# A change to a kernel

A Trainium2 kernel in raw Bass. Each change is traced through the code before it is run; then its result is given, and at the end why.

## The inputs

The reference program's inputs, by name, type and shape:

~~~text
L0_attn_x: float32 [8, 256, 128]
L0_attn_Wq: float32 [512, 128]
L0_attn_Wk: float32 [512, 128]
L0_attn_Wv: float32 [1024, 128]
L0_attn_Wg: float32 [1024, 128]
L0_attn_Wo: float32 [128, 1024]
L0_attn_gn_weight: float32 [1024]
L0_attn_gn_bias: float32 [1024]
L0_ffn_ln1_g: float32 [128]
L0_ffn_ln1_b: float32 [128]
L0_ffn_w_qkv: float32 [128, 384]
L0_ffn_b_qkv: float32 [384]
L0_ffn_w_o: float32 [128, 128]
L0_ffn_b_o: float32 [128]
L0_ffn_ln2_g: float32 [128]
L0_ffn_ln2_b: float32 [128]
L0_ffn_gate_w: float32 [128, 8]
L0_ffn_gate_b: float32 [8]
L0_ffn_W1: float32 [8, 128, 512]
L0_ffn_b1: float32 [8, 512]
L0_ffn_W2: float32 [8, 512, 128]
L0_ffn_b2: float32 [8, 128]
~~~

## The kernel

This version passes the check below. Parts that the changes do not touch are left out, as marked.

~~~python
from contextlib import ExitStack
import numpy as np
import concourse.bass as bass
from concourse import mybir
F32 = mybir.dt.float32
F32R = mybir.dt.float32r
U32 = mybir.dt.uint32
ALU = mybir.AluOpType
ACT = mybir.ActivationFunctionType
AX = mybir.AxisListType
P = 128
SEQ = 256
D = 128
CT = 4
CH = CT * P
# ... lines 16 to 18 left out
GA = 4
E, FT = 8, 4
HR, DR = 8, 64
# ... lines 22 to 24 left out
        self.sem, self.per = sem, per
    def __call__(self, n, k):
        return n * self.per + k
def constants(NT):
# ... lines 29 to 31 left out
    cos = np.tile(np.cos(emb).T, (2, 1)).astype(np.float32)
    sin = np.tile(np.sin(emb).T * np.where(np.arange(DR) < DR // 2, -1.0, 1.0)[:, None], (2, 1)).astype(np.float32)
# ... lines 34 to 48 left out
    return {
        "c_ident": np.eye(P, dtype=np.float32), "c_cos": cos, "c_sin": sin,
        "c_decay": dec.astype(np.float32).reshape(P, HR * 3 * P),
        "c_iota": np.tile(np.arange(E, dtype=np.float32), (P, 1)), "c_mask": mask,
    }
def laid_out(w):
    def strips(v):
        v = v.reshape(-1, GA, 4, 1, DK)
        return np.concatenate([v, v, v, np.zeros_like(v)], 3).reshape(-1, GA * P)
    def tiles(v):
        return v.reshape(-1, P, v.shape[1]).transpose(2, 0, 1)
    qkv, bias = w["L0_ffn_w_qkv"], w["L0_ffn_b_qkv"]
    bqk = np.stack([strips(bias[k * D:(k + 1) * D]).reshape(GA, P).T for k in range(2)], 1)
    bqk[AUG::32, 1, :] = 1.0
    bql = np.zeros_like(bqk)
    for j in range(4):
# ... lines 65 to 78 stand in the diff
    x_d = a["L0_attn_x"]
    NTOK = x_d.shape[0] * x_d.shape[1]
    NT = NTOK // P
    NCH = NTOK // CH
    ctx = ExitStack()
    scope = [ctx]
    with ctx:
        def sb(name, shape, dt=F32):
            return scope[0].enter_context(nc.sbuf_tensor(name, shape, dt))
# ... lines 88 to 101 left out
        bv_bc = sb("bv_bc", [P, D])
        bo_bc = sb("bo_bc", [P, D])
        gb_bc = sb("gb_bc", [P, E])
        vec = sb("vec", [P, 52])
        ident = sb("ident", [P, P])
        cos = sb("cos", [P, SEQ])
        sin = sb("sin", [P, SEQ])
        decay = sb("decay", [P, HR, 3 * P])
# ... lines 110 to 116 stand in the diff
        vaug = sb("vaug", [P, CT, HA, 32])
        msp = sb("msp", [P, 2, 2, P])
        ln_t = sb("ln_t", [P, 6, CT])
        st = sb("st", [P, CT, 6])
        mv = sb("mv", [P, CT, 2])
        r1 = sb("r1", [P, CT])
        r12 = sb("r12", [P, CT])
# ... lines 124 to 129 stand in the diff
        hi = sb("hi", [P, 2, CH], F32R)
        qp = sb("qp", [P, GA, CH], F32R)
        kp = sb("kp", [P, GA, CH], F32R)
        qm = sb("qm", [P, 2, SEQ], F32R)
        pt = sb("pt", [P, 2, 2, 2 * SEQ])
        ou = sb("ou", [P, 2, SEQ])
        rec = sb("rec", [P, 2, 2, 4])
        o_tm = sb("o_tm", [P, CT, D])
        oT = sb("oT", [P, CH])
        x1 = sb("x1", [P, CT, D])
# ... lines 140 to 144 left out
        lg = sb("lg", [P, CT, E])
# ... lines 146 to 149 left out
        ev = sb("ev", [P, CT])
        den = sb("den", [P, CT])
        gw1 = sb("gw1", [P, CT])
        gw2 = sb("gw2", [P, CT])
# ... lines 154 to 181 stand in the diff
        w1_high = sg("w1_high", 0)
        w1_low = sg("w1_low", 0)
        f = {k: sg("f_" + k, v) for k, v in dict(
            stat=8, rstd=1, xn=4, z=4, xnb=1, hTp=1, hT=1, qkp=8, tqk=8, hi=8, pack=8, vps=1, vaug=1,
            s_ps=16, smax=16, mTp=8, qm=8, st_ps=16, pexp=16, pv=16, ou=8, oqp=8, rec=8, o_tm=8, oTp=1, oT=1,
            x1p=1, x1=1, stat2=8, rstd2=1, z2=4, h2Tp=1, h2n=1, h2h=1, h2l=1, lgp=1, lg=1, top=4, tix=4, dv=2, ev=1, gw=3, ewab=8,
            ewn=1, ew=1, ewTp=1, ewT=1, half=1, b2p=1, acc0=1, zps=32, hid=32, outp=8, tmp=8, acc=7, x_done=1, chain=6, chain2=1).items()}
# ... lines 189 to 203 stand in the diff
            if rnd == 0:
                eng.pre(e, n0, 0)
            eng.turn(e, n0 - 1, -1, False, True, False)
            eng.steps(e, n0, 0, False, True)
            eng.turn(e, n0, 0, True, True, False)
            with e.Fori(1, NCH - 1) as c:
                eng.steps(e, c + n0, c, True, True)
                eng.turn(e, c + n0, c, True, True, True)
            last = n0 + NCH - 1
# ... lines 213 to 224 left out
        def filler(first, on, do):
            piece = first
            def fill(many):
                nonlocal piece
                for _ in range(many if on else 0):
                    do(piece)
                    piece += 1
            return fill
        def score_banks(u, moe):
            return slice(0, 2) if moe or (u >= 2 and u % 2 == 0) else slice(6, 8)
        def hidden_bank(piece, alone):
# ... lines 236 to 244 stand in the diff
            for p in range(PROJ):
                eng.piece(e, 0, 0, 0, p, 2)
        def run_ret(e, eng):
            eng.steps(e, 0, range(2 * HR), False, True)
            with e.Fori(1, NCH - 1) as c:
                eng.steps(e, c, range(2 * HR), True, True)
            eng.steps(e, NCH - 1, range(2 * HR + LAG), True, False)
            for p in OUT:
                eng.piece(e, 2 * NCH - 1, NCH - 1, 1, p)
        def planned(e, eng, c, u, gap, before, after):
            for p in PLAN[u % HR][gap] if u < 2 * HR else ():
                half = u // HR
                if p < PROJ and (half == 0 or after):
                    eng.piece(e, 2 * c + 1 + half, c + half, 1 - half, p)
                if p >= PROJ and (half == 1 or before):
                    eng.piece(e, 2 * c - 1 + half, c - 1 + half, 1 - half, p)
        def on_way(u, before):
            return u < 2 * HR and (u >= 0 or before)
        def wait_earlier(e, sig, n, k):
# ... lines 264 to 269 stand in the diff
            for dst, src in (
                (ident[:], a["c_ident"]), (vec[:], a["vec"]), (wv[:], a["wv"]), (bqk[:], a["bqk"]), (bql[:], a["bql"]),
                (wqp[:].rearrange("p g j a k -> p (g j a k)"), a["wqp"]), (wkp[:].rearrange("p g j a k -> p (g j a k)"), a["wkp"]),
                (bv_bc[:], a["L0_ffn_b_qkv"][2 * D:3 * D].partition_broadcast(P)), (mask[:], a["c_mask"]),
            ):
                e.dma_start(dst, src).then_inc(ld["w"], 16)
            e.dma_start(x_sb[:, CT:, :], x_tok[:, CT:, :]).then_inc(ld["x"], 16)
            for dst, src in (
                (iota[:], a["c_iota"]), (wo[:], a["L0_ffn_w_o"]), (gate_w[:], a["L0_ffn_gate_w"]),
                (bo_bc[:], a["L0_ffn_b_o"].partition_broadcast(P)), (gb_bc[:], a["L0_ffn_gate_b"].partition_broadcast(P)),
                (b2[:], a["L0_ffn_b2"]),
            ):
                e.dma_start(dst, src).then_inc(ld["late"], 16)
# ... lines 283 to 293 stand in the diff
            e.wait_ge(stored, 16 * NCH)
        class PoolFfn:
            @staticmethod
            def pre(e, n, c):
                e.wait_ge(f["stat"].sem, f["stat"](n, 8))
                e.sem_inc(passed)
                e.tensor_scalar(ln_t[:, 0, :], mv[:, :, 1], 1.0, EPS, ALU.mult, ALU.add).then_inc(f["chain"].sem, 1)
# ... lines 301 to 305 left out
                e.tensor_tensor(ln_t[:, 1, :], r1[:], r1[:], ALU.mult).then_inc(f["chain"].sem, 1)
                e.wait_ge(f["chain"].sem, f["chain"](n, 3))
                e.sem_inc(passed)
                e.tensor_tensor(ln_t[:, 2, :], ln_t[:, 1, :], mv[:, :, 1], ALU.mult).then_inc(f["chain"].sem, 1)
                e.wait_ge(f["chain"].sem, f["chain"](n, 4))
                e.sem_inc(passed)
                e.tensor_scalar(ln_t[:, 3, :], ln_t[:, 2, :], 1.0, EPS, ALU.mult, ALU.add).then_inc(f["chain"].sem, 1)
# ... lines 313 to 317 left out
                e.tensor_tensor(r12[:], r1[:], ln_t[:, 4, :], ALU.mult).then_inc(f["rstd"].sem, 1)
            @staticmethod
            def turn(e, n, c, tail, head, moe):
                fill = filler(REST, moe, lambda piece: PoolFfn.piece(e, n - 1, c - 1, piece))
                fill(3)
                if tail:
                    e.wait_ge(f["stat2"].sem, f["stat2"](n, 8))
                    e.sem_inc(passed)
                    e.tensor_scalar(ln_t[:, 5, :], mv2[:, :, 1], 1.0, EPS, ALU.mult, ALU.add).then_inc(f["chain2"].sem, 1)
# ... lines 327 to 331 left out
            def piece(e, n, c, piece):
                if not finishes(piece):
                    return
                x = piece // 4 - 1
                e.wait_ge(f["tmp"].sem, f["tmp"](n, x + 1))
                before = f["acc"] if x else f["acc0"]
                e.wait_ge(before.sem, before(n, x or 1))
                e.sem_inc(passed)
                xc = x_flat[:, bass.ds(c * CH, CH)]
                e.tensor_tensor(xc, xc, tmp[:, x % 2, :], ALU.add).then_inc((f["acc"] if x < E - 1 else f["x_done"]).sem, 1)
            @staticmethod
            def steps(e, n, c, moe, ahead):
                fill = filler(0, moe, lambda piece: PoolFfn.piece(e, n - 1, c - 1, piece))
                fill(START + FILL)
                if not moe:
                    e.wait_ge(ld["late"], 16 * NLD_LATE)
                e.wait_ge(f["xn"].sem, f["xn"](n, 4))
                e.tensor_tensor(xn[:], xn[:], bo_bc[:].unsqueeze(1).broadcast_to([P, CT, D]), ALU.add).then_inc(f["xnb"].sem, 1)
                fill(4 * FILL)
                if ahead:
                    PoolFfn.pre(e, n + 1, c + 1)
                fill(3 * FILL)
# ... lines 354 to 357 left out
        class PoolRet:
            @staticmethod
            def norm(e, c):
                e.wait_ge(r["stat"].sem, r["stat"](c, 8))
                e.sem_inc(passed)
                e.tensor_scalar(ln_t[:, 0, :], mv[:, :, 1], 1.0, EPS, ALU.mult, ALU.add).then_inc(r["chain_z"].sem, 1)
                e.wait_ge(r["chain_z"].sem, r["chain_z"](c, 1))
                e.sem_inc(passed)
# ... lines 366 to 375 stand in the diff
                    b = u % 2
                    wait_earlier(e, r["oh"], 2 * c, 2 * u - 2)
                    e.wait_ge(r["omv"].sem, r["omv"](2 * c, 2 * u + 2))
                    e.sem_inc(passed)
                    e.tensor_scalar(ors[:, b, 0, :], omv[:, b, :, 1], 1.0, EPS, ALU.mult, ALU.add).then_inc(r["chain"].sem, 1)
                    e.wait_ge(r["chain"].sem, r["chain"](2 * c, u + 1))
                    e.sem_inc(passed)
                    e.tensor_tensor(ors[:, b, 1, :], ors[:, b, 0, :], mhalf[:, 0:2], ALU.pow).then_inc(r["ors"].sem, 1)
                def gate(u):
                    h, bb = u % HR, u // HR % 2
# ... lines 386 to 392 stand in the diff
                    planned(e, PoolRet, c, u, 0, before, after)
                    if on_way(u - 1, before):
                        group_rstd(u - 1)
                    planned(e, PoolRet, c, u, 1, before, after)
                    if u == 3 and after:
                        PoolRet.norm(e, c + 1)
                    if u == 3 and not after:
                        PoolFfn.pre(e, NCH, 0)
# ... lines 401 to 415 left out
        class DveFfn:
# ... lines 417 to 420 left out
            def rows(e, n, c):
                e.wait_ge(f["stat"].sem, f["stat"](n, 8))
                e.wait_ge(f["rstd"].sem, f["rstd"](n, 1))
                for t in range(CT):
                    e.tensor_scalar(z[:, t, :], x_flat[:, bass.ds((c * CT + t) * D, D)], mv[:, t, 0:1], r12[:, t:t + 1],
                                    ALU.subtract, ALU.mult).then_inc(f["z"].sem, 1)
# ... lines 427 to 431 left out
            def pack(e, n, i):
                e.wait_ge(f["hi"].sem, f["hi"](n, i + 1))
                e.wait_ge(f["tqk"].sem, f["tqk"](n, i + 1))
                e.scalar_tensor_tensor((kp if i % 2 else qp)[:, i // 2, :], hi[:, i % 2, :], mask[:, 1, i % 2:i % 2 + 1], tqk[:, i % 2, :],
                                       ALU.mult, ALU.add).then_inc(f["pack"].sem, 1)
            @staticmethod
            def value_rows(e, n, bank):
                e.wait_ge(f["vps"].sem, f["vps"](n, 1))
                e.tensor_tensor(vaug[:, :, :, 0:DK], ps[:, bank, :].rearrange("p (t h k) -> p t h k", t=CT, k=DK),
                                bv_bc[:].rearrange("p (h k) -> p h k", k=DK).unsqueeze(1).broadcast_to([P, CT, HA, DK]), ALU.add).then_inc(f["vaug"].sem, 1)
            @staticmethod
            def weigh(e, n, s):
                bb, g = divmod(s, GA)
# ... lines 445 to 448 left out
                e.tensor_tensor(o_tm[:, 2 * bb:2 * bb + 2, 32 * g:32 * g + 32].rearrange("p q (j k) -> p q j k", k=DK), o[:, :, :, 0:DK],
                                rec[:, s % 2, :, :].unsqueeze(3).broadcast_to([P, 2, 4, DK]), ALU.mult).then_inc(f["o_tm"].sem, 1)
# ... lines 451 to 456 left out
            def piece(e, n, piece):
                if not finishes(piece):
                    return
                x = piece // 4 - 1
                e.wait_ge(f["outp"].sem, f["outp"](n, x + 1))
                if x == 0:
                    e.wait_ge(f["ew"].sem, f["ew"](n, 1))
                if x:
                    e.wait_ge(f["acc"].sem, f["acc"](n, max(x - 1, 1)))
                e.tensor_tensor(tmp[:, x % 2, :].rearrange("p (t d) -> p t d", d=D), ps[:, 7, :].rearrange("p (t d) -> p t d", d=D),
                                ew[:, :, x:x + 1].broadcast_to([P, CT, D]), ALU.mult).then_inc(f["tmp"].sem, 1)
            @staticmethod
            def steps(e, n, c, moe, ahead):
# ... lines 470 to 480 left out
                for s in range(8):
                    bb, g = divmod(s, GA)
# ... lines 483 to 507 left out
            def turn(e, n, c, tail, head, moe):
# ... lines 509 to 541 left out
                    e.scalar_tensor_tensor(xc, x1c, 0.5, xc, ALU.mult, ALU.add).then_inc(f["half"].sem, 1)
# ... lines 543 to 549 left out
                    e.wait_ge(f["h2h"].sem, f["h2h"](n, 1))
                    e.tensor_tensor(h2l[:], h2n[:], h2h[:].bitcast(F32), ALU.subtract).then_inc(f["h2l"].sem, 1)
# ... lines 552 to 555 left out
                    e.wait_ge(f["half"].sem, f["half"](n, 1))
                    e.tensor_tensor(xc, xc, ps[:, 4, :], ALU.add).then_inc(f["acc0"].sem, 1)
                fill(PIECES - REST - 9)
                if tail:
# ... lines 560 to 562 left out
                        e.wait_ge(f["tmp"].sem, f["tmp"](n - 1, E))
                        e.sem_inc(passed)
                    e.tensor_copy(ew[:], ewn[:]).then_inc(f["ew"].sem, 1)
            @staticmethod
            def residual(e, n, c):
                for t in range(CT):
                    e.tensor_scalar(xn[:, t, :], x_flat[:, bass.ds((c * CT + t) * D, D)], mv[:, t, 0:1], r1[:, t:t + 1], ALU.subtract, ALU.mult).then_inc(f["xn"].sem, 1)
            @staticmethod
            def choose(e, n):
                e.wait_ge(ld["late"], 16 * NLD_LATE)
                e.wait_ge(f["lgp"].sem, f["lgp"](n, 1))
                e.tensor_tensor(lg[:], ps[:, 4, 0:CT * E].rearrange("p (t x) -> p t x", x=E), gb_bc[:].unsqueeze(1).broadcast_to([P, CT, E]), ALU.add).then_inc(f["lg"].sem, 1)
# ... lines 575 to 585 left out
            def route(e, n):
                e.wait_ge(f["ev"].sem, f["ev"](n, 1))
                e.tensor_scalar(den[:], ev[:], 2.0, 2.0, ALU.mult, ALU.add).then_inc(f["gw"].sem, 1)
# ... lines 589 to 591 left out
                e.tensor_tensor(gw2[:], ev[:], gw1[:], ALU.mult).then_inc(f["gw"].sem, 1)
                e.wait_ge(f["gw"].sem, f["gw"](n, 3))
                e.wait_ge(f["dv"].sem, f["dv"](n, 2))
                for t in range(CT):
                    e.tensor_scalar(ew_a[:, t, :], iota[:], tif[:, t, 0:1], gw1[:, t:t + 1], ALU.is_equal, ALU.mult).then_inc(f["ewab"].sem, 1)
                    e.tensor_scalar(ew_b[:, t, :], iota[:], tif[:, t, 1:2], gw2[:, t:t + 1], ALU.is_equal, ALU.mult).then_inc(f["ewab"].sem, 1)
                e.wait_ge(f["ewab"].sem, f["ewab"](n, 8))
                e.tensor_tensor(ewn[:], ew_a[:], ew_b[:], ALU.add).then_inc(f["ewn"].sem, 1)
# ... lines 600 to 603 left out
        class DveRet:
# ... lines 605 to 610 left out
            def rows(e, c):
                e.wait_ge(r["stat"].sem, r["stat"](c, 8))
                e.wait_ge(r["rstd"].sem, r["rstd"](c, 1))
                for t in range(CT):
                    e.tensor_scalar(z[:, t, :], x_flat[:, bass.ds((c * CT + t) * D, D)], mv[:, t, 0:1], r1[:, t:t + 1],
                                    ALU.subtract, ALU.mult).then_inc(r["z"].sem, 1)
            @staticmethod
            def norm(e, c):
                DveRet.stats(e, c)
                DveRet.rows(e, c)
            @staticmethod
            def piece(e, s, c, bb, p, base=6):
# ... lines 623 to 638 stand in the diff
                    xs = x_flat[:, bass.ds(s * (SEQ // P * D), SEQ // P * D)]
                    e.scalar_tensor_tensor(xs, ps[:, 5, 0:SEQ // P * D], 0.5, xs, ALU.mult, ALU.add).then_inc(r["x_done"].sem, 1)
            @staticmethod
            def steps(e, c, steps, before, after):
                def decayed(u):
                    e.wait_ge(r["scp"].sem, r["scp"](2 * c, u + 1))
                    wait_earlier(e, r["op"], 2 * c, u - 1)
                    e.tensor_tensor(sc[:, u % 2, :], ps[:, u % 2, 0:3 * P], decay[:, u % HR, :], ALU.mult).then_inc(r["sc"].sem, 1)
                def group_stats(u):
# ... lines 648 to 650 left out
                    for q in range(2):
                        e.bn_stats(ost[:, b, q, :], ps[:, 2 + b, q * P:(q + 1) * P]).then_inc(r["ost"].sem, 1)
                    for q in range(2):
                        e.wait_ge(r["ost"].sem, r["ost"](2 * c, 2 * u + q + 1))
                        e.sem_inc(passed)
                        e.bn_aggr(omv[:, b, q, :], ost[:, b, q, :]).then_inc(r["omv"].sem, 1)
                def group_shift(u):
                    b = u % 2
                    e.wait_ge(r["ors"].sem, r["ors"](2 * c, u + 1))
                    e.scalar_tensor_tensor(ors[:, b, 2, :], omv[:, b, :, 0], -1.0, ors[:, b, 1, :], ALU.mult, ALU.mult).then_inc(r["shift"].sem, 1)
# ... lines 661 to 679 left out
        def _(e):
            e.wait_ge(ld["x0"], 16)
            run(e, DveFfn, DveRet)
        class ActFfn:
# ... lines 684 to 687 left out
            def evac_out(e, n, s):
# ... lines 689 to 691 left out
                e.activation(ou[:, s % 2, :], ps[:, 4, 0:SEQ], ACT.Identity).then_inc(f["ou"].sem, 1)
# ... lines 693 to 700 left out
                e.activation(hid[:, x % 2, k, :], ps[:, hidden_bank(piece, alone), :], ACT.Relu, bias=vec[:, B1 + piece:B1 + piece + 1]).then_inc(f["hid"].sem, 1)
            @staticmethod
            def steps(e, n, c, moe, ahead):
                fill = filler(0, moe, lambda piece: ActFfn.hidden(e, n - 1, piece))
                def grown(u):
                    e.wait_ge(f["st_ps"].sem, f["st_ps"](n, u + 1))
                    if u >= 2:
                        e.wait_ge(f["pv"].sem, f["pv"](n, u - 1))
                    e.activation(pt[:, u % 2, :, :], ps[:, 2:4, :], ACT.Exp, scale=float(DK) ** -0.5).then_inc(f["pexp"].sem, 1)
                fill(START)
                for s in range(8):
                    fill(1)
                    grown(2 * s)
                    if s:
                        ActFfn.evac_out(e, n, s - 1)
                    fill(1)
                    grown(2 * s + 1)
                    fill(FILL - 2)
                    if not moe and n == 0:
                        e.wait_ge(ld["moe"], 16 * NLD_MOE)
                        e.activation(w1h[:, s, :], w1_in[:, s * FT * P:(s + 1) * FT * P], ACT.Identity).then_inc(w1_high.sem, 1)
                ActFfn.evac_out(e, n, 7)
            @staticmethod
            def turn(e, n, c, tail, head, moe):
                fill = filler(REST, moe, lambda piece: ActFfn.hidden(e, n - 1, piece))
                def query_key(*groups):
                    for i in groups if head else ():
                        e.wait_ge(f["qkp"].sem, f["qkp"](n + 1, i + 1))
                        if i >= 2:
                            e.wait_ge(f["pack"].sem, f["pack"](n + 1, i - 1))
                        e.activation(hi[:, i % 2, :], ps[:, i % 4, :], ACT.Identity, bias=bqk[:, i % 2, i // 2:i // 2 + 1]).then_inc(f["hi"].sem, 1)
                        e.activation(tqk[:, i % 2, :], ps[:, i % 4, :], ACT.Identity, scale=mask[:, 0, i % 2:i % 2 + 1], bias=bql[:, i % 2, i // 2:i // 2 + 1]).then_inc(f["tqk"].sem, 1)
                if not tail:
                    e.wait_ge(ld["w"], 16 * NLD_W)
                if head:
                    e.wait_ge(f["hTp"].sem, f["hTp"](n + 1, 1))
                    e.activation(hT[:], ps[:, 3, :], ACT.Identity, scale=vec[:, G1:G1 + 1], bias=vec[:, L1B:L1B + 1]).then_inc(f["hT"].sem, 1)
                fill(1)
                if tail:
                    e.wait_ge(f["oTp"].sem, f["oTp"](n, 1))
                    e.activation(oT[:], ps[:, 5, :], ACT.Identity).then_inc(f["oT"].sem, 1)
# ... lines 742 to 745 left out
                if tail:
                    e.wait_ge(f["h2Tp"].sem, f["h2Tp"](n, 1))
                    e.activation(h2n[:], ps[:, 5, :], ACT.Identity, scale=vec[:, G2:G2 + 1], bias=vec[:, L2B:L2B + 1]).then_inc(f["h2n"].sem, 1)
# ... lines 749 to 754 left out
                if tail:
                    e.wait_ge(f["h2n"].sem, f["h2n"](n, 1))
                    e.activation(h2h[:], h2n[:], ACT.Identity).then_inc(f["h2h"].sem, 1)
                query_key(5, 6, 7)
                if tail:
                    e.wait_ge(f["ewTp"].sem, f["ewTp"](n, 1))
                    e.activation(ewT[:], ps[0:E, 5, :], ACT.Identity).then_inc(f["ewT"].sem, 1)
# ... lines 762 to 765 left out
        class ActRet:
            @staticmethod
            def norm(e, c):
                pass
            @staticmethod
            def piece(e, s, c, bb, p, base=6):
                bank = ps[:, base + p % 2, :]
# ... lines 773 to 784 stand in the diff
            @staticmethod
            def steps(e, c, steps, before, after):
                def normed(u):
                    b = u % 2
                    e.wait_ge(r["shift"].sem, r["shift"](2 * c, u + 1))
                    wait_earlier(e, r["ohTp"], 2 * c, u - 1)
                    for q in range(2):
                        e.activation(oh[:, b, q, :], ps[:, 2 + b, q * P:(q + 1) * P], ACT.Identity, scale=ors[:, b, 1, q:q + 1],
                                     bias=ors[:, b, 2, q:q + 1]).then_inc(r["oh"].sem, 1)
                def affine(u):
                    h = u % HR
                    e.wait_ge(r["ohTp"].sem, r["ohTp"](2 * c, u + 1))
                    wait_earlier(e, r["yT"], 2 * c, u - 1)
                    e.activation(on[:, u % 2, :], ps[:, 4, 0:SEQ], ACT.Identity, scale=vec[:, GNW + h:GNW + h + 1],
                                 bias=vec[:, GNB + h:GNB + h + 1]).then_inc(r["on"].sem, 1)
                for u in steps:
                    planned(e, ActRet, c, u, 0, before, after)
                    if on_way(u - 2, before):
                        normed(u - 2)
                    if on_way(u - 3, before):
                        affine(u - 3)
                    planned(e, ActRet, c, u, 1, before, after)
# ... lines 807 to 809 left out
        def transposes(e, dst, src, sig):
            for t in range(CT):
                last = e.transpose(dst(t), src(t), ident[:])
            last.then_inc(sig.sem, 1)
        class PeFfn:
# ... lines 815 to 818 left out
            def query_key(e, n, i):
# ... lines 820 to 822 left out
                e.matmul(ps[:, i % 4, :], wp, hT[:], start=True, stop=True).then_inc(f["qkp"].sem, 1)
            @staticmethod
            def value_rows(e, n, bank):
                for t in range(CT):
                    last = e.matmul(ps[:, bank, t * D:(t + 1) * D], hT[:, t * P:(t + 1) * P], wv[:], start=True, stop=True)
                last.then_inc(f["vps"].sem, 1)
            @staticmethod
            def scores(e, n, s, pr, moe):
                bb, g = divmod(s, GA)
                lo = bb * SEQ
# ... lines 833 to 841 left out
                bank = ps[:, score_banks(u, moe), :]
                for q in range(2):
                    for jj in range(2):
                        j = 32 * (2 * pr + jj)
                        last = e.matmul(bank[:, jj, q * SEQ:(q + 1) * SEQ], qp[j:j + 32, g, lo + q * P:lo + (q + 1) * P],
# ... lines 847 to 849 left out
            def scores_t(e, n, s, pr):
                bb, g = divmod(s, GA)
                lo = bb * SEQ
# ... lines 853 to 859 left out
                for q in range(2):
                    for jj in range(2):
                        j = 32 * (2 * pr + jj)
                        last = e.matmul(ps[:, 2 + jj, q * SEQ:(q + 1) * SEQ], kp[j:j + 32, g, lo + q * P:lo + (q + 1) * P],
# ... lines 864 to 866 left out
            def values(e, n, s, pr):
                bb, g = divmod(s, GA)
# ... lines 869 to 874 left out
                for jj in range(2):
                    j = 2 * pr + jj
                    for k in range(2):
                        last = e.matmul(ps[32 * j:32 * j + 32, 4, 0:SEQ], vaug[:, 2 * bb + k, 4 * g + j, :], pt[:, u % 2, jj, k * SEQ:(k + 1) * SEQ],
# ... lines 879 to 881 left out
            def out_t(e, n, s):
# ... lines 883 to 885 left out
                for q in range(2):
                    last = e.transpose(ps[:, 5, q * P:(q + 1) * P], ou[:, s % 2, q * P:(q + 1) * P], ident[:])
                last.then_inc(f["oqp"].sem, 1)
            @staticmethod
            def expert_piece(e, n, piece, alone=False):
                x, k = divmod(piece, 4)
                if x < E:
                    if piece == 0:
                        e.wait_ge(f["h2l"].sem, f["h2l"](n, 1))
# ... lines 895 to 897 left out
                        e.wait_ge(f["hid"].sem, f["hid"](n, piece + 1 - held))
                    parts = ((w1h, h2h), (w1l, h2h), (w1h, h2l))
                    for i, (w, h) in enumerate(parts):
                        last = e.matmul(ps[:, hidden_bank(piece, alone), :], w[:, x, k * P:(k + 1) * P], h[:], start=(i == 0), stop=(i == 2))
                    last.then_inc(f["zps"].sem, 1)
                if x:
                    if k == 0:
                        e.wait_ge(f["hid"].sem, f["hid"](n, FT * x))
                        if x >= 2:
                            e.wait_ge(f["tmp"].sem, f["tmp"](n, x - 1))
                        else:
                            e.wait_ge(f["ew"].sem, f["ew"](n, 1))
                    for i in range(FT):
                        last = e.matmul(ps[:, 7, k * D:(k + 1) * D], hid[:, (x - 1) % 2, i, k * P:(k + 1) * P], w2[:, x - 1, i, :],
# ... lines 912 to 915 left out
            def steps(e, n, c, moe, ahead):
                fill = filler(0, moe, lambda piece: PeFfn.expert_piece(e, n - 1, piece))
                PeFfn.scores(e, n, 0, 0, moe)
                fill(1)
                if not moe:
                    PeFfn.query_key(e, n, 4)
                    PeFfn.query_key(e, n, 5)
                PeFfn.scores(e, n, 0, 1, moe)
                fill(START - 1)
                if not moe:
                    PeFfn.query_key(e, n, 6)
                    PeFfn.query_key(e, n, 7)
                    PeFfn.value_rows(e, n, 4)
                for s in range(8):
                    e.wait_ge(f["smax"].sem, f["smax"](n, 2 * s + 2))
                    if s >= 2:
                        e.wait_ge(f["o_tm"].sem, f["o_tm"](n, s - 1))
                    for q in range(2):
                        last = e.transpose(ps[:, 5, q * P:(q + 1) * P], msp[:, s % 2, q, :], ident[:])
                    last.then_inc(f["mTp"].sem, 1)
                    if s < 7:
                        PeFfn.scores(e, n, s + 1, 0, moe)
                    fill(1)
                    PeFfn.scores_t(e, n, s, 0)
                    if s:
                        PeFfn.values(e, n, s - 1, 1)
                    if s < 7:
                        PeFfn.scores(e, n, s + 1, 1, moe)
                    fill(1)
                    PeFfn.scores_t(e, n, s, 1)
                    fill(FILL - 3)
                    if s:
                        PeFfn.out_t(e, n, s - 1)
                    PeFfn.values(e, n, s, 0)
                    fill(1)
                PeFfn.values(e, n, 7, 1)
            @staticmethod
            def turn(e, n, c, tail, head, moe):
# ... lines 954 to 975 left out
                if tail:
                    e.wait_ge(ld["late"], 16 * NLD_LATE)
                    e.wait_ge(f["oT"].sem, f["oT"](n, 1))
                    for t in range(CT):
                        last = e.matmul(ps[:, 4, t * D:(t + 1) * D], oT[:, t * P:(t + 1) * P], wo[:], start=True, stop=True)
                    last.then_inc(f["x1p"].sem, 1)
# ... lines 982 to 991 left out
                if tail:
                    e.wait_ge(f["h2n"].sem, f["h2n"](n, 1))
                    for t in range(CT):
                        last = e.matmul(ps[:, 4, t * E:(t + 1) * E], h2n[:, t * P:(t + 1) * P], gate_w[:], start=True, stop=True)
                    last.then_inc(f["lgp"].sem, 1)
# ... lines 997 to 1002 left out
                if tail:
                    e.wait_ge(f["ewn"].sem, f["ewn"](n, 1))
                    for t in range(CT):
                        last = e.transpose(ps[0:E, 5, t * P:(t + 1) * P], ewn[:, t, :], ident[:])
                    last.then_inc(f["ewTp"].sem, 1)
                fill(1)
                if tail:
                    e.wait_ge(f["ewT"].sem, f["ewT"](n, 1))
                    for t in range(CT):
                        last = e.matmul(ps[:, 4, t * D:(t + 1) * D], ewT[:, t * P:(t + 1) * P], b2[:], start=True, stop=True)
                    last.then_inc(f["b2p"].sem, 1)
# ... lines 1014 to 1018 left out
        class PeRet:
            @staticmethod
            def norm(e, c):
# ... lines 1022 to 1033 stand in the diff
                    t = p - OUT[0]
                    e.wait_ge(r["yT"].sem, r["yT"](s, 8))
                    wait_earlier(e, r["x_done"], s, 0)
                    for h in range(HR):
                        last = e.matmul(ps[:, 5, t * D:(t + 1) * D], yT[:, bb, h, t * P:(t + 1) * P], rwo[:, h, :], start=(h == 0), stop=(h == HR - 1))
                    if t == 1:
                        last.then_inc(r["wop"].sem, 1)
                    return
                bank = ps[:, base + p % 2, :]
                if p >= 3:
                    PeRet.released(e, s, p - 2)
                elif p and not (isinstance(s, int) and s == 0):
                    PeRet.released(e, s - 1, p + PROJ - 3)
                    if isinstance(s, int) and s == 1:
                        e.wait_ge(f["tmp"].sem, NCH * E)
                if p == 0:
                    e.wait_ge(ld["r"], 16 * NLD_R)
                    e.wait_ge(r["z"].sem, r["z"](c, 4))
                    wait_earlier(e, r["x_done"], s, -2)
# ... lines 1053 to 1072 stand in the diff
                def scores(u):
# ... lines 1074 to 1083 stand in the diff
                    e.wait_ge(r["sc"].sem, r["sc"](2 * c, u + 1))
                    if h == 0:
                        e.wait_ge(r["vr"].sem, r["vr"](2 * c, 4 * (u // HR) + 4))
                    wait_earlier(e, r["oh"], 2 * c, 2 * u - 2)
                    v = [vr[:, bb, k, h * P:(h + 1) * P] for k in range(2)]
                    e.matmul(ps[:, 2 + b, 0:P], sc[:, b, 0:P], v[0], start=True, stop=True)
                    e.matmul(ps[:, 2 + b, P:2 * P], sc[:, b, P:2 * P], v[0], start=True, stop=False)
                    e.matmul(ps[:, 2 + b, P:2 * P], sc[:, b, 2 * P:3 * P], v[1], start=False, stop=True).then_inc(r["op"].sem, 1)
                def normed_t(u):
                    e.wait_ge(r["oh"].sem, r["oh"](2 * c, 2 * u + 2))
                    wait_earlier(e, r["on"], 2 * c, u)
                    for q in range(2):
                        last = e.transpose(ps[:, 4, q * P:(q + 1) * P], oh[:, u % 2, q, :], ident[:])
                    last.then_inc(r["ohTp"].sem, 1)
                for u in steps:
                    if on_way(u, before):
                        scores(u)
                    planned(e, PeRet, c, u, 0, before, after)
                    if on_way(u - 1, before):
                        values(u - 1)
                    if on_way(u - 3, before):
                        normed_t(u - 3)
                    planned(e, PeRet, c, u, 1, before, after)
# ... lines 1107 to 1122 left out
~~~

## The check

Each version is built for the chip and then run in the instruction-level simulator with its race detector on. The run must end, and the outputs must be finite and agree with the reference within bounds. A version can fail by a data race, a semaphore race, a deadlock, NaN or inf, wrong values, a read of memory that it has not written, or a refusal by the build. The simulator fills memory that was never written with NaN and refuses most reads of bytes that still belong to an earlier tile.

## Change 1, to the kernel above

~~~diff
--- before.py
+++ after.py
@@ -65,14 +65,13 @@
         for k, row in enumerate((32 * j + 16, 32 * j + 8)):
             bql[row:row + DK, k] = bqk[row:row + DK, k]
     qk = np.concatenate([w["L0_attn_Wq"], w["L0_attn_Wk"]], 0)
-    swapped = qk.reshape(-1, 2, DR // 2, D)[:, ::-1].reshape(qk.shape)
     gn = [w["L0_attn_gn_" + k].reshape(HR, P).T for k in ("weight", "bias")]
     ln = [w["L0_ffn_" + k][:, None] for k in ("ln1_g", "ln1_b", "ln2_g", "ln2_b")]
     return {
         "wqp": strips(qkv[:, 0:D]), "wkp": strips(qkv[:, D:2 * D]), "wv": qkv[:, 2 * D:], "bqk": bqk, "bql": bql,
         "vec": np.concatenate([w["L0_ffn_b1"].reshape(E * FT, P).T] + gn + ln, 1),
         "w1": w["L0_ffn_W1"].transpose(1, 0, 2), "w2": w["L0_ffn_W2"].reshape(E, FT, P, D).transpose(2, 0, 1, 3),
-        "rw": tiles(np.concatenate([qk, w["L0_attn_Wv"], w["L0_attn_Wg"]], 0)), "rrot": tiles(swapped),
+        "rw": tiles(np.concatenate([qk, w["L0_attn_Wv"], w["L0_attn_Wg"]], 0)),
         "rwo": w["L0_attn_Wo"].reshape(D, HR, P).transpose(2, 1, 0),
     }
 def build(nc, a, out):
@@ -110,7 +109,6 @@
         iota = sb("iota", [P, E])
         mask = sb("mask", [P, 2, 2])
         rw = sb("rw", [P, 24, P])
-        rrot = sb("rrot", [P, 8, P])
         rwo = sb("rwo", [P, HR, D])
         mhalf = sb("mhalf", [P, CT])
         B1, GNW, GNB, G1, L1B, G2, L2B = 0, 32, 40, 48, 49, 50, 51
@@ -124,6 +122,11 @@
         z = sb("z", [P, CT, D])
         ffn_only = ExitStack()
         scope[0] = ffn_only
+        h2h = sb("h2h", [P, CH], F32R)
+        h2l = sb("h2l", [P, CH], F32R)
+        hid = sb("hid", [P, 2, FT, CH])
+        tmp = sb("tmp", [P, 2, CH])
+        ew = sb("ew", [P, CT, E])
         xn = sb("xn", [P, CT, D])
         hT = sb("hT", [P, CH])
         tqk = sb("tqk", [P, 2, CH])
@@ -154,28 +157,22 @@
         ew_a = sb("ew_a", [P, CT, E])
         ew_b = sb("ew_b", [P, CT, E])
         ewn = sb("ewn", [P, CT, E])
-        ew = sb("ew", [P, CT, E])
-        h2h = sb("h2h", [P, CH], F32R)
-        h2l = sb("h2l", [P, CH], F32R)
-        hid = sb("hid", [P, 2, FT, CH])
-        tmp = sb("tmp", [P, 2, CH])
         ffn_only.close()
         scope[0] = ctx
-        zT = sb("zT", [P, SEQ])
-        ra = sb("ra", [P, 2, SEQ])
-        rb = sb("rb", [P, 2, SEQ])
-        th = sb("th", [P, 2, 2 * SEQ])
-        qr = sb("qr", [P, 2, 4, SEQ])
-        kr = sb("kr", [P, 2, 4, SEQ])
-        vr = sb("vr", [P, 2, 2, HR * P])
-        sgT = sb("sgT", [P, 2, HR, SEQ])
+        yT = sb("yT", [P, 2, HR, SEQ])
         sc = sb("sc", [P, 2, 3 * P])
         ost = sb("ost", [P, 2, 2, 6])
         omv = sb("omv", [P, 2, 2, 2])
         ors = sb("ors", [P, 2, 3, 2])
         oh = sb("oh", [P, 2, 2, P])
         on = sb("on", [P, 2, SEQ])
-        yT = sb("yT", [P, 2, HR, SEQ])
+        sg1 = sb("sg1", [P, HR, SEQ])
+        zT = sb("zT", [P, SEQ])
+        th = sb("th", [P, 2, 2 * SEQ])
+        qkr = [sb("qr", [P, 2, 4, SEQ]), sb("kr", [P, 2, 4, SEQ])]
+        swap = sb("swap", [P, 2, 4, SEQ])
+        vr = sb("vr", [P, 2, 2, HR * P])
+        sgT = [sb("sg0", [P, HR, SEQ]), sg1]
         ps = ctx.enter_context(nc.psum_tensor("ps", [P, 8, 512], F32))
         ld = {k: ctx.enter_context(nc.semaphore("ld_" + k)) for k in ("x0", "x", "w", "late", "moe", "r")}
         zeroed = sg("zeroed", 0)
@@ -189,15 +186,16 @@
         r = {k: sg("r_" + k, v) for k, v in dict(
             stat=8, rstd=1, z=4, chain_z=1).items()}
         r.update({k: sg("r_" + k, v) for k, v in dict(
-            zTp=1, zT=1, qkp=8, rab=16, rot=8, vp=4, vr=4, gp=4, th=4, sgT=4, scp=8, sc=8, op=8, ost=16, omv=16,
+            zTp=1, zT=1, qkp=4, qk=4, swap_q=64, swap_k=64, swap_sin=2, cos=2, rot=2, vp=4, vr=4, gp=4, th=4, sgT=4, scp=8, sc=8, op=8, ost=16, omv=16,
             chain=8, ors=8, shift=8, oh=16, ohTp=8, on=8, yT=8, wop=1, x_done=1).items()})
+        swapped = r["swap_q"], r["swap_k"]
         stored = ctx.enter_context(nc.semaphore("stored"))
         passed = ctx.enter_context(nc.semaphore("passed"))
         x_flat = x_sb[:].rearrange("p n d -> p (n d)")
         x_tok = x_d.rearrange("b (t p) d -> p (b t) d", p=P)
         w1_in = hid[:].rearrange("p b k t -> p (b k t)")
         out_tok = out.rearrange("b (t p) d -> p (b t) d", p=P)
-        NLD_W, NLD_LATE, NLD_MOE, NLD_R = 9, 6, 2, 6
+        NLD_W, NLD_LATE, NLD_MOE, NLD_R = 9, 6, 2, 5
         block = ctx.enter_context(nc.Block())
         def run_ffn(e, eng, rnd):
             n0 = rnd * NCH
@@ -236,9 +234,10 @@
             return 0 if alone and piece % 2 else 6
         def finishes(piece):
             return piece >= 4 and piece % 4 == 3
-        PROJ, OUT = 17, (17, 18)
+        PROJ, OUT = 13, (13, 14)
         PLAN = (((0,), (1,)), ((2,), (3,)), ((4,), (5,)), ((6,), (7,)),
-                ((8,), (OUT[0],)), ((9, 10), (OUT[1],)), ((11, 12), (13,)), ((14, 15), (16,)))
+                ((8,), (OUT[0],)), ((9,), (OUT[1],)), ((10,), (11,)), ((12,), ()))
+        TURNED = (6, 8)
         LAG = 4
         def start_ret(e, eng):
             eng.norm(e, 0)
@@ -264,6 +263,24 @@
             count = sig(n, k)
             if not (isinstance(count, int) and count <= 0):
                 e.wait_ge(sig.sem, count)
+        class SpRet:
+            @staticmethod
+            def norm(e, c):
+                pass
+            @staticmethod
+            def piece(e, s, c, bb, p, base=6):
+                if p in (2, 4):
+                    b = p // 2 - 1
+                    e.wait_ge(r["qk"].sem, r["qk"](s, p))
+                    wait_earlier(e, r["rot"], s, b - 1)
+                    for i in range(4):
+                        lo, other = i * DR // 2, (i ^ 1) * DR // 2
+                        e.dma_start(swap[lo:lo + DR // 2, b, :, :], qkr[b][other:other + DR // 2, bb, :, :]).then_inc(swapped[b].sem, 16)
+            @staticmethod
+            def steps(e, c, steps, before, after):
+                for u in steps:
+                    for gap in range(2):
+                        planned(e, SpRet, c, u, gap, before, after)
         @block.sync
         def _(e):
             e.dma_start(x_sb[:, 0:CT, :], x_tok[:, 0:CT, :]).then_inc(ld["x0"], 16)
@@ -283,11 +300,12 @@
             e.dma_start(w1_in, a["w1"].rearrange("p x f -> p (x f)")).then_inc(ld["moe"], 16)
             e.dma_start(w2[:], a["w2"]).then_inc(ld["moe"], 16)
             e.dma_start(rw[:], a["rw"]).then_inc(ld["r"], 16)
-            e.dma_start(rrot[:], a["rrot"]).then_inc(ld["r"], 16)
             e.dma_start(rwo[:], a["rwo"]).then_inc(ld["r"], 16)
             e.dma_start(decay[:], a["c_decay"].rearrange("p (h k) -> p h k", h=HR)).then_inc(ld["r"], 16)
             e.dma_start(cos[:], a["c_cos"]).then_inc(ld["r"], 16)
             e.dma_start(sin[:], a["c_sin"]).then_inc(ld["r"], 16)
+            start_ret(e, SpRet)
+            run_ret(e, SpRet)
             with e.Fori(0, NCH) as c:
                 e.wait_ge(f["x_done"].sem, f["x_done"](c + NCH, 1))
                 e.dma_start(out_tok[:, bass.ds(c * CT, CT), :], x_sb[:, bass.ds(c * CT, CT), :]).then_inc(stored, 16)
@@ -366,10 +384,10 @@
                 e.tensor_tensor(r1[:], ln_t[:, 0, :], mhalf[:], ALU.pow).then_inc(r["rstd"].sem, 1)
             @staticmethod
             def piece(e, s, c, bb, p, base=6):
-                if 1 <= p <= 8:
-                    i = p - 1
-                    e.wait_ge(r["rab"].sem, r["rab"](s, 2 * i + 2))
-                    e.tensor_tensor((kr if i % 2 else qr)[:, bb, i // 2, :], ra[:, i % 2, :], rb[:, i % 2, :], ALU.add).then_inc(r["rot"].sem, 1)
+                if p in TURNED:
+                    b = TURNED.index(p)
+                    e.wait_ge(swapped[b].sem, swapped[b](s, 64))
+                    e.tensor_tensor(qkr[b][:, bb, :, :], qkr[b][:, bb, :, :], cos[:].unsqueeze(1).broadcast_to([P, 4, SEQ]), ALU.mult).then_inc(r["cos"].sem, 1)
             @staticmethod
             def steps(e, c, steps, before, after):
                 def group_rstd(u):
@@ -386,7 +404,7 @@
                     e.wait_ge(r["on"].sem, r["on"](2 * c, u + 1))
                     if h == 0:
                         e.wait_ge(r["sgT"].sem, r["sgT"](2 * c, 4 * (u // HR) + 4))
-                    e.tensor_tensor(yT[:, bb, h, :], on[:, u % 2, :], sgT[:, bb, h, :], ALU.mult).then_inc(r["yT"].sem, 1)
+                    e.tensor_tensor(yT[:, bb, h, :], on[:, u % 2, :], sgT[bb][:, h, :], ALU.mult).then_inc(r["yT"].sem, 1)
                 for u in steps:
                     if on_way(u - 4, before):
                         gate(u - 4)
@@ -623,16 +641,17 @@
                 bank = ps[:, base + p % 2, :]
                 if p == 0:
                     e.wait_ge(ld["r"], 16 * NLD_R)
-                if 1 <= p <= 8:
-                    i = p - 1
-                    for k, (table, dst) in enumerate(((cos, ra), (sin, rb))):
-                        e.wait_ge(r["qkp"].sem, r["qkp"](s, i + 1))
-                        wait_earlier(e, r["rot"], s, i - 1)
-                        e.tensor_tensor(dst[:, i % 2, :], bank[:, k * SEQ:(k + 1) * SEQ], table[:], ALU.mult).then_inc(r["rab"].sem, 1)
-                if 13 <= p <= 16:
-                    i = p - 13
+                if p in TURNED:
+                    b = TURNED.index(p)
+                    e.wait_ge(swapped[b].sem, swapped[b](s, 64))
+                    e.tensor_tensor(swap[:, b, :, :], swap[:, b, :, :], sin[:].unsqueeze(1).broadcast_to([P, 4, SEQ]), ALU.mult).then_inc(r["swap_sin"].sem, 1)
+                    e.wait_ge(r["swap_sin"].sem, r["swap_sin"](s, b + 1))
+                    e.wait_ge(r["cos"].sem, r["cos"](s, b + 1))
+                    e.tensor_tensor(qkr[b][:, bb, :, :], qkr[b][:, bb, :, :], swap[:, b, :, :], ALU.add).then_inc(r["rot"].sem, 1)
+                if 9 <= p <= 12:
+                    i = p - 9
                     e.wait_ge(r["th"].sem, r["th"](s, i + 1))
-                    e.scalar_tensor_tensor(sgT[:, bb, 2 * i:2 * i + 2, :], th[:, i % 2, :].rearrange("p (h t) -> p h t", h=2), 1.0,
+                    e.scalar_tensor_tensor(sgT[bb][:, 2 * i:2 * i + 2, :], th[:, i % 2, :].rearrange("p (h t) -> p h t", h=2), 1.0,
                                            bank.rearrange("p (h t) -> p h t", h=2), ALU.add, ALU.mult).then_inc(r["sgT"].sem, 1)
                 if p == OUT[1]:
                     e.wait_ge(r["wop"].sem, r["wop"](s, 1))
@@ -773,12 +792,16 @@
                 if p == 0:
                     e.wait_ge(r["zTp"].sem, r["zTp"](s, 1))
                     e.activation(zT[:], ps[:, 5, 0:SEQ], ACT.Identity).then_inc(r["zT"].sem, 1)
+                if 1 <= p <= 4:
+                    b, i = divmod(p - 1, 2)
+                    e.wait_ge(r["qkp"].sem, r["qkp"](s, p))
+                    e.activation(qkr[b][:, bb, 2 * i:2 * i + 2, :], bank.rearrange("p (h t) -> p h t", h=2), ACT.Identity).then_inc(r["qk"].sem, 1)
+                if 5 <= p <= 8:
+                    i = p - 5
+                    e.wait_ge(r["vp"].sem, r["vp"](s, i + 1))
+                    e.activation(vr[:, bb, i // 2, (i % 2) * 512:(i % 2 + 1) * 512], bank, ACT.Identity).then_inc(r["vr"].sem, 1)
                 if 9 <= p <= 12:
                     i = p - 9
-                    e.wait_ge(r["vp"].sem, r["vp"](s, i + 1))
-                    e.activation(vr[:, bb, i // 2, (i % 2) * 512:(i % 2 + 1) * 512], bank, ACT.Identity).then_inc(r["vr"].sem, 1)
-                if 13 <= p <= 16:
-                    i = p - 13
                     e.wait_ge(r["gp"].sem, r["gp"](s, i + 1))
                     wait_earlier(e, r["sgT"], s, i - 1)
                     e.activation(th[:, i % 2, :], bank, ACT.Tanh, scale=0.5).then_inc(r["th"].sem, 1)
@@ -1022,12 +1045,12 @@
                 pass
             @staticmethod
             def released(e, s, p):
-                if p <= 8:
-                    e.wait_ge(r["rab"].sem, r["rab"](s, 2 * p))
-                elif p <= 12:
-                    e.wait_ge(r["vr"].sem, r["vr"](s, p - 8))
+                if p <= 4:
+                    e.wait_ge(r["qk"].sem, r["qk"](s, p))
+                elif p <= 8:
+                    e.wait_ge(r["vr"].sem, r["vr"](s, p - 4))
                 else:
-                    e.wait_ge(r["sgT"].sem, r["sgT"](s, p - 12))
+                    e.wait_ge(r["sgT"].sem, r["sgT"](s, p - 8))
             @staticmethod
             def piece(e, s, c, bb, p, base=6):
                 if p in OUT:
@@ -1053,20 +1076,19 @@
                     for t in range(2):
                         last = e.transpose(ps[:, 5, t * P:(t + 1) * P], z[:, 2 * bb + t, :], ident[:])
                     last.then_inc(r["zTp"].sem, 1)
-                elif p <= 8:
+                elif p <= 4:
                     if p == 1:
                         e.wait_ge(r["zT"].sem, r["zT"](s, 1))
-                    i = p - 1
-                    for k, w in enumerate((rw, rrot)):
-                        last = e.matmul(bank[:, k * SEQ:(k + 1) * SEQ], w[:, i // 2 + 4 * (i % 2), :], zT[:], start=True, stop=True)
+                    for k in range(2):
+                        last = e.matmul(bank[:, k * SEQ:(k + 1) * SEQ], rw[:, 2 * (p - 1) + k, :], zT[:], start=True, stop=True)
                     last.then_inc(r["qkp"].sem, 1)
-                elif p <= 12:
-                    t, half = divmod(p - 9, 2)
+                elif p <= 8:
+                    t, half = divmod(p - 5, 2)
                     w = rw[:, 8 + 4 * half:12 + 4 * half, :].rearrange("p k o -> p (k o)")
                     e.matmul(bank, zT[:, t * P:(t + 1) * P], w, start=True, stop=True).then_inc(r["vp"].sem, 1)
                 else:
                     for k in range(2):
-                        last = e.matmul(bank[:, k * SEQ:(k + 1) * SEQ], rw[:, 16 + 2 * (p - 13) + k, :], zT[:], start=True, stop=True)
+                        last = e.matmul(bank[:, k * SEQ:(k + 1) * SEQ], rw[:, 16 + 2 * (p - 9) + k, :], zT[:], start=True, stop=True)
                     last.then_inc(r["gp"].sem, 1)
             @staticmethod
             def steps(e, c, steps, before, after):
@@ -1074,10 +1096,10 @@
                     h, bb = u % HR, u // HR % 2
                     j, hp = 64 * (h % 2), h // 2
                     if h == 0:
-                        e.wait_ge(r["rot"].sem, r["rot"](2 * c, 8 * (u // HR) + 8))
+                        e.wait_ge(r["rot"].sem, r["rot"](2 * c, 2 * (u // HR) + 2))
                     wait_earlier(e, r["sc"], 2 * c, u - 1)
-                    e.matmul(ps[:, u % 2, 0:SEQ], kr[j:j + DR, bb, hp, 0:P], qr[j:j + DR, bb, hp, :], start=True, stop=True)
-                    e.matmul(ps[:, u % 2, SEQ:SEQ + P], kr[j:j + DR, bb, hp, P:SEQ], qr[j:j + DR, bb, hp, P:SEQ],
+                    e.matmul(ps[:, u % 2, 0:SEQ], qkr[1][j:j + DR, bb, hp, 0:P], qkr[0][j:j + DR, bb, hp, :], start=True, stop=True)
+                    e.matmul(ps[:, u % 2, SEQ:SEQ + P], qkr[1][j:j + DR, bb, hp, P:SEQ], qkr[0][j:j + DR, bb, hp, P:SEQ],
                              start=True, stop=True).then_inc(r["scp"].sem, 1)
                 def values(u):
                     h, bb, b = u % HR, u // HR % 2, u % 2
~~~

### Trace

1. The diff, hunk by hunk.
- `laid_out` drops `swapped` and the `rrot` array; `build` drops the `rrot` buffer.
- `h2h, h2l, hid, tmp, ew` move to the front of the `ffn_only` region.
- The retention buffers laid over that region are reordered: `yT, sc, ost, omv, ors, oh, on, sg1, zT, th, qr, kr, swap, vr, sg0`; `ra`, `rb` go.
- Semaphores: `rab` goes, `qkp` is 4 per step, `rot` 2; `qk, swap_q, swap_k, swap_sin, cos` are new. `NLD_R` is 5.
- `PROJ` is 13, `OUT` (13, 14), `PLAN` is new, `TURNED` is (6, 8).
- A new `SpRet` makes the half swap with DMAs on SP.
- Pool multiplies by `cos`; DVE multiplies `swap` by `sin` and adds. Act evacuates q and k. PE's `released`, `piece` and `scores` are renumbered.

2. Space. Retention was zT 1024 + ra, rb 4096 + th 4096 + qr, kr 16384 + vr 16384 + sgT 16384 + sc 3072 + small 176 + oh, on 4096 + yT 16384 = 82096 bytes. It is now 86192. The growth of 4096 equals the freed `rrot` (8·128·4). The FFN part keeps its size, so the total does not rise.

3. Are old bytes still live when retention starts? Offsets in the shared region: h2h 0, h2l 2048, hid 4096–20480, tmp 20480–24576, ew to 24704, xn, hT, tqk to 32896. Retention, sizes added without alignment: yT 0–16384, sc to 19456, ost, omv, ors to 19632, oh to 21680, on to 23728, sg1 23728–31920, zT to 32944, th to 37040, qr to 45232, kr to 53424, swap to 61616, vr to 78000, sg0 to 86192.
In this region `start_ret` (s=0, bb=0) writes only zT, th, qkr, swap, vr and sg0, all above 31920, so the late expert data below 24704 is untouched. The attention buffers under them (tqk, hi, qp, kp, pt, oT and x1 among them) have their last readers ahead of these pieces on DVE, PE and Act: PE's p=0 waits `r["z"]`, which DVE increments after its FFN tail. The `run` lines are left out; this order rests on the printed waits.

4. First writes below 24704.
- sc: `decayed(0)` waits `scp`, from PE after the expert matmuls; matmuls complete in program order by the Trainium skill's TensorE page. hid is then dead.
- ost and omv follow `op` on PE. ors is first written by Pool, after `omv`.
- oh over tmp: Act waits `shift`, which needs `ors`, signalled by Pool after its FFN additions that read tmp.
- yT over h2h and hid: `gate(0)` waits `on`, downstream of the same chain.
- sg1 over the end of tmp and ew: its first write is DVE p=9 with s=1. DVE's earlier p=6 waits `r["cos"](1, 1)`=3, raised by Pool after its last tmp read. Each Pool core runs its share in order, so that completion covers the earlier reads; PE has also waited `f["tmp"]` at NCH·E.
None is unordered.

5. The way back to the FFN. hT (26752–28800) lies over sg1. PE's last `OUT` piece waits `yT(s, 8)`, so every gate has read sg1 before the transposes behind `hTp`; Act writes hT after that. DVE writes xn after its own wait for `wop`. Closed as far as the printed lines go.

6. Projection values. PE p=1 uses tiles 0 and 1, p=2 tiles 2 and 3, p=3 tiles 4 and 5, p=4 tiles 6 and 7. `divmod(p - 1, 2)` sends them to qr[0:2], qr[2:4], kr[0:2], kr[2:4], matching the former `i // 2 + 4 * (i % 2)`. V runs p=5..8 with `p - 5`, and the gates p=9..12 take tiles 16..23.

7. The swap. For i=0..3, lo is 0, 32, 64, 96 and `(i ^ 1) * DR // 2` is 32, 0, 96, 64. Each DMA moves [32, 4, 256], partitions through dim 0 alone, inside its tensor. The exchange of 32-row halves in each 64-row head is what `swapped` did to the weights, and `sin` carries the minus sign. The sum x·cos + swapped·sin is the same rotation.

8. Does SP read finished data? `r["qk"](s, 2)` is 4s+2 for q, `(s, 4)` is 4s+4 for k: Act's increments after both parts. The Trainium skill's DMA page warns that DMAs sharing a semaphore can pass a partial count. Here four give 64 per step and readers wait for 64(s+1). Can the next step's DMAs fill a missing part? Before step s+1, q waits rot 2s+1 and k waits rot 2s+2; each follows a reader that waited for all four. Counts are never mixed, and those waits also protect `swap` from overwriting.

9. In-place rotation. Pool overwrites qkr only after `swapped[b](s, 64)`, so the DMAs have read it and Act's write precedes. DVE waits the same, multiplies `swap`, waits `swap_sin(s, b + 1)` for its own write, then `cos(s, b + 1)`, then adds. Scores at u=8, c=0 wait rot(0, 4), which is both sums of s=1. All operands are SBUF and start at partition 0; Pool touches no PSUM. `cos` arrives before Pool by PE's `ld["r"]` wait at p=0; loads are rw, rwo, decay, cos, sin = 5.

10. Reuse across halves.
- qkr: at u=8 Act writes bb=0 after PE's `qkp`, which comes after scores(7). Ordered.
- vr: p=5 at u=2 follows values(-1) at u=0 on PE.
- sgT, now p=9 at u=5, earlier than before: `OUT[0]` at u=4 gap 1 waits `yT(2c-1, 8)` on PE before the p=9 matmul, hence before DVE's write. For s=1 there was no earlier reader.

11. PSUM. p=3 waits p=1's evacuation, and so on; p=1 of the next step waits p=11 (both odd banks), p=2 waits p=12. `released` names qk to 4, vr to 8, sgT to 12. Start uses banks 2 and 3; values(0) into bank 2 waits `sc`, which DVE issues after the p=12 read. Bank 5: p=1 waits `zT` before `OUT` overwrites, and p=0 waits `x_done(s, -2)`.

12. Cycles? SP at p=2 waits Act at u=1; Pool and DVE at u=3 wait SP; k at u=4 waits Act's p=4 at u=2. PE's p=5 and p=6 need only Act's qk. In `start_ret`, PE p=11 needs DVE p=9, behind the k swap, which needs PE p=4 only. Every wait points to the same or an earlier plan entry. SP issues all loads first, and stores only need the later FFN round. DVE's full step loop is left out.

13. Weighing. The riskiest new access is sg1 over tmp and ew, closed by DVE's `e.wait_ge(r["cos"].sem, r["cos"](s, b + 1))` at s=1; next comes the DMA into `swap`, closed by `wait_earlier(e, r["rot"], s, b - 1)`. No fault stands on the printed lines, so the version should pass; the left-out interleaving is the remaining risk.

Verdict before the run: it passes the check (chance of passing: 82 in 100).

### Result

The version passed the check.

## Why change 1 passed

A near version failed with a semaphore race:

~~~text
SemaphoreRace: DVE (I-2232) waits for semaphore $175 r_swap >= 64, which can be met by SP (I-77) (incremented it to 16), SP (I-78) (incremented it to 32), SP (I-79) (incremented it to 48), SP (I-80) (incremented it to 64) and also by SP (I-80) (incremented it to 64), SP (I-82) (incremented it to 80), SP (I-83) (incremented it to 96), SP (I-84) (incremented it to 112): on hardware the wait may pass after either.
~~~

From that version to this one:

~~~diff
--- before.py
+++ after.py
@@ -187,6 +187,7 @@
             stat=8, rstd=1, z=4, chain_z=1).items()}
         r.update({k: sg("r_" + k, v) for k, v in dict(
-            zTp=1, zT=1, qkp=4, qk=4, swap=8 * 16, swap_sin=2, cos=2, rot=2, vp=4, vr=4, gp=4, th=4, sgT=4, scp=8, sc=8, op=8, ost=16, omv=16,
+            zTp=1, zT=1, qkp=4, qk=4, swap_q=64, swap_k=64, swap_sin=2, cos=2, rot=2, vp=4, vr=4, gp=4, th=4, sgT=4, scp=8, sc=8, op=8, ost=16, omv=16,
             chain=8, ors=8, shift=8, oh=16, ohTp=8, on=8, yT=8, wop=1, x_done=1).items()})
+        swapped = r["swap_q"], r["swap_k"]
         stored = ctx.enter_context(nc.semaphore("stored"))
         passed = ctx.enter_context(nc.semaphore("passed"))
@@ -275,5 +276,5 @@
                     for i in range(4):
                         lo, other = i * DR // 2, (i ^ 1) * DR // 2
-                        e.dma_start(swap[lo:lo + DR // 2, b, :, :], qkr[b][other:other + DR // 2, bb, :, :]).then_inc(r["swap"].sem, 16)
+                        e.dma_start(swap[lo:lo + DR // 2, b, :, :], qkr[b][other:other + DR // 2, bb, :, :]).then_inc(swapped[b].sem, 16)
             @staticmethod
             def steps(e, c, steps, before, after):
@@ -386,5 +387,5 @@
                 if p in TURNED:
                     b = TURNED.index(p)
-                    e.wait_ge(r["swap"].sem, r["swap"](s, 64 * (b + 1)))
+                    e.wait_ge(swapped[b].sem, swapped[b](s, 64))
                     e.tensor_tensor(qkr[b][:, bb, :, :], qkr[b][:, bb, :, :], cos[:].unsqueeze(1).broadcast_to([P, 4, SEQ]), ALU.mult).then_inc(r["cos"].sem, 1)
             @staticmethod
@@ -643,5 +644,5 @@
                 if p in TURNED:
                     b = TURNED.index(p)
-                    e.wait_ge(r["swap"].sem, r["swap"](s, 64 * (b + 1)))
+                    e.wait_ge(swapped[b].sem, swapped[b](s, 64))
                     e.tensor_tensor(swap[:, b, :, :], swap[:, b, :, :], sin[:].unsqueeze(1).broadcast_to([P, 4, SEQ]), ALU.mult).then_inc(r["swap_sin"].sem, 1)
                     e.wait_ge(r["swap_sin"].sem, r["swap_sin"](s, b + 1))
~~~

The place most likely to break is the count on the swap DMAs. SP issues four DMAs for q at p=2 and four for k at p=4, each adding 16. The k group's guard, `wait_earlier(e, r["rot"], s, b - 1)`, asks for 2s with b=1, which the previous step already meets. So k's DMAs can be in flight before anyone has seen q's four land.

The near version put both groups on `swap=8 * 16`, and its reader waited for 64 at s=0, b=0. The message shows DVE's wait for `r_swap >= 64` met by I-77 to I-80, or with I-82, I-83 and I-84 (80, 96, 112) among the increments. Those last three are likely k's.

Here `then_inc(swapped[b].sem, 16)` gives each group its own semaphore, and `swapped[b](s, 64)` is 64s+64, so only q's four DMAs can meet q's wait. Across steps, the next q group waits rot 2s+1 and the next k group 2s+2; each of those adds follows the DVE wait for all four.

The Trainium skill's DMA page states the rule: two DMAs in flight on one semaphore can fill each other's count, so use one semaphore per in-flight slot. The message applies it to this pair. The passing version's behaviour on a chip was not run.

The trace in hindsight. Step 8 decided it: four DMAs give 64 per step, the reader waits 64(s+1), and the rot waits 2s+1 and 2s+2 keep one step's increments out of the next. It asks only about the next step; that k's DMAs do not feed q's wait follows from `swapped[b]`, which "Counts are never mixed" covers without spelling it out. That is the pair the near version raced on. Steps 3, 5 and 12 rested partly on left-out lines (`run`, DVE's step loop). The pass settles those order and deadlock doubts for the simulator; nothing is shown for a chip.

To carry over. When a change makes groups of DMAs signal completion to waiting engines, check for each wait whether another group's DMAs on the same semaphore can add to it while ordered neither after that wait nor after the increments it counts; if so, one cure is to give each group its own semaphore, as here, another a wait that puts the later group behind the first group's increments or its reader.
